# A change to a kernel

A Trainium2 kernel in raw Bass. Each change is traced through the code before it is run; then its result is given, and at the end why.

## The inputs

From the reference program:

~~~python
kernel_name = 'mk_adaln_ffn_d2_seqx_r8_5d3135'
~~~

The reference program's inputs, by name, type and shape:

~~~text
x: float32 [128, 32, 512]
cond_128: float32 [128, 128]
fside_S_0: float32 [32]
L0_cond_W0: float32 [128, 128]
L0_cond_b0: float32 [128]
L0_cond_W1: float32 [128, 128]
L0_cond_b1: float32 [128]
L0_cond_W2: float32 [128, 8]
L0_cond_b2: float32 [8]
L0_cond_weight: float32 [8, 32, 32, 1]
L0_cond_bias_k: float32 [8, 32]
L0_ffn_W_base: float32 [512, 512]
L0_ffn_b_base: float32 [512]
L0_ffn_enc0: float32 [32, 512]
L0_ffn_enc1: float32 [8, 512]
L0_ffn_coefs0: float32 [3, 512, 32]
L0_ffn_coefs1: float32 [3, 512, 8]
L0_ffn_mask0: bool [3, 512, 32]
L0_ffn_mask1: bool [3, 512, 8]
L1_cond_weight: float32 [32, 8, 9]
L1_cond_c_weight: float32 [32, 128]
L1_ffn_w1: float32 [1376, 512]
L1_ffn_w2: float32 [512, 1376]
L1_ffn_w3: float32 [1376, 512]
~~~

## The kernel

This version passes the check below. Parts that the changes do not touch are left out, as marked.

~~~python
import concourse.bass as bass
from concourse import mybir
from contextlib import ExitStack
FP32 = mybir.dt.float32
BF16 = mybir.dt.bfloat16
ALU = mybir.AluOpType
ACT = mybir.ActivationFunctionType
AX = mybir.AxisListType
P = 128
BATCH, CH, H = 128, 32, 512
PH = 4
Q = H // PH
TB = P // CH
TILES = BATCH // TB
KATT = 8
EXPERTS = 3
RANK = 40
GROUPS, TAPS = 4, 9
GC = CH // GROUPS
SLOTS = TAPS + 2 * (PH - 1)
HID = 1376
HK = (HID + P - 1) // P
HL = HID - (HK - 1) * P
CHUNKS = [(0, 464), (464, 464), (928, 448)]
NC = len(CHUNKS)
CW = 464
EGROUPS = [(0, 4), (4, 8), (8, HK)]
COND_OPS = 3 * P + KATT + CH + 2
COND_ROWS = H + CH + KATT
EPS = 1e-5
MAGIC = 12582912.0
U1, U2 = 4, 2
STAGE0 = 21
def build(nc, x, cond_ops, cond_rows, expert_ops, wbT, enc, coefs, masks, fT, convw, fw1, fw3, fw2, out):
    ctx = ExitStack()
    with ctx:
        def sb(name, shape, dt):
            return ctx.enter_context(nc.sbuf_tensor(name, shape, dt))
        def sem(name):
            return ctx.enter_context(nc.semaphore(name))
# ... lines 41 to 44 left out
        step = sb("step", [P, TILES], FP32)
        ident = sb("ident", [P, P], FP32)
        identb = sb("identb", [P, P], BF16)
        wsum = sb("wsum", [P, 3, 2], FP32)
        wtot = sb("wtot", [P, 3, 2], FP32)
        wmean = sb("wmean", [P, 3], FP32)
        whalf = sb("whalf", [P, 2, 3], FP32)
        REGION = 10240
        region = sb("region", [P, REGION], FP32)
        used = [0]
        def cut(n):
            used[0] += n
            assert used[0] <= REGION, used[0]
            return region[:, used[0] - n:used[0]]
        mixw = cut(TILES * P).rearrange("p (t c) -> p t c", t=TILES)
        rows6 = cut(TILES * P // 2).bitcast(BF16)
        weff = cut(PH * H).rearrange("p (r n) -> p r n", r=PH)
        xs = cut(U1 * H).rearrange("p (s r q) -> p s r q", s=U1, r=PH)
        used1 = used[0]
        used[0] = 0
        gate = cut(2 * HID).rearrange("p (s n) -> p s n", s=2)
        g = cut(2 * HID).rearrange("p (s n) -> p s n", s=2)
        gmag = cut(HID)
        gq = cut(HID).bitcast(BF16).rearrange("p (s n) -> p s n", s=2)
        hT = cut(HK * P).bitcast(BF16).rearrange("p (s k c) -> p s k c", s=2, k=HK)
        used[0] = used1
        yT = [sb(f"yT{s}", [P, PH, P], FP32) for s in range(2)]
        x1p = [sb(f"x1p{s}", [P, TB, Q + 2], FP32) for s in range(2)]
        toep = sb("toep", [P, SLOTS, CH], FP32)
        zmax = sb("zmax", [P, P], FP32)
        mraw = sb("mraw", [P, 1], FP32)
        step1 = sb("step1", [P, 1], FP32)
        scale = sb("scale", [P, 2], FP32)
        srep = sb("srep", [P, P], FP32)
        zs = sb("zs", [P, PH, P], FP32)
        neg = sb("neg", [P, HID], BF16)
        ft_sb = x1_all[:, 0:4, :]
        wb_sb = x1_all[:, 4:8, :]
        cf_sb = x1_all[:, 9, 0:EXPERTS * PH * RANK].rearrange("p (e n) -> p e n", e=EXPERTS)
        mcf = x1_all[:, 8, 0:EXPERTS * PH * RANK].rearrange("p (e n) -> p e n", e=EXPERTS)
        cfs = x1_all[:, 10, 0:2 * PH * RANK].rearrange("p (a n) -> p a n", a=2)
        mk_sb = x1_all[:, 15, H // 2:H // 2 + EXPERTS * PH * RANK // 4].bitcast(mybir.dt.uint8).rearrange("p (e n) -> p e n", e=EXPERTS)
# ... lines 87 to 99 left out
        ones1 = x1_all[0:1, 13, 384:512]
        cr_sb = x1_all[0:1, 17:19, :].rearrange("p a n -> p (a n)")[:, 0:COND_ROWS]
        bb_sb, fs_sb, b2_sb = cr_sb[:, 0:H], cr_sb[:, H:H + CH], cr_sb[:, H + CH:COND_ROWS]
        enc_sb = x1_all[0:RANK, 14, :]
        g_sb = x1_all[0:RANK, 11, :]
# ... lines 105 to 111 left out
        bbr = x1_all[0:1, 19:20, :]
        bbs = x1_all[0:1, 20, :].bitcast(BF16)[:, 0:H]
        bbs2 = x1_all[0:1, 20, :].bitcast(BF16)[:, H:2 * H]
        bbs3 = x1_all[0:1, 15, :].bitcast(BF16)
        bb3 = sb("bb3", [P, H], BF16)
        sel = sb("sel", [P, 2, P], BF16)
        stage = x1_all[:, STAGE0:TILES, :].rearrange("p t n -> p (t n)")[:, 0:PH * HID]
        stage2 = x1_all[:, STAGE0:TILES, :].rearrange("p t n -> p (t n)")[:, 0:HK * H]
        ps = ctx.enter_context(nc.psum_tensor("ps", [P, 8, 512], FP32))
        gT = ps[:, 4:7, 0:4 * P // 2].bitcast(BF16)
        ld_cond = sem("ld_cond")
        ld_fold = sem("ld_fold")
        ld_wb = sem("ld_wb")
        ld_rows1 = sem("ld_rows1")
        ld_exp = sem("ld_exp")
        ld_conv = sem("ld_conv")
        ld_rows = sem("ld_rows")
        zeroed = sem("zeroed")
        dve0 = sem("dve0")
        h1_mm, h1_act, h2_mm, h2_act = sem("h1_mm"), sem("h1_act"), sem("h2_mm"), sem("h2_act")
        ctx_mm, logit_mm, exp_act = sem("ctx_mm"), sem("logit_mm"), sem("exp_act")
        attT_mm, aggb_mm, aggw_mm = sem("attT_mm"), sem("aggb_mm"), sem("aggw_mm")
        nmax_done, att_done, attT_done, cb_done = sem("nmax_done"), sem("att_done"), sem("attT_done"), sem("cb_done")
        bb_done, cfs_done, g_mm, g_ev = sem("bb_done"), sem("cfs_done"), sem("g_mm"), sem("g_ev")
        weff_mm, weff_ev, mix_ev, ctx_ev = sem("weff_mm"), sem("weff_ev"), sem("mix_ev"), sem("ctx_ev")
        ld_w = sem("ld_w")
        w_abs = sem("w_abs")
        pool0 = sem("pool0")
# ... lines 140 to 142 left out
        w_free = sem("w_free")
        x_loaded = [sem(f"x_loaded{s}") for s in range(U1)]
        shuffled = [sem(f"shuffled{s}") for s in range(2)]
        yT_mm, yT_ev = sem("yT_mm"), sem("yT_ev")
        x1_mm, x1_done = sem("x1_mm"), sem("x1_done")
        z_mm, zmax_done, zmaxT_mm = sem("z_mm"), sem("zmax_done"), sem("zmaxT_mm")
        mraw_done, step_done, scale_done = sem("mraw_done"), sem("step_done"), sem("scale_done")
        srep_mm, srep_done, zs_done, zq_done = sem("srep_mm"), sem("srep_done"), sem("zs_done"), sem("zq_done")
        steps_kept = sem("steps_kept")
        gpart_done = sem("gpart_done")
        deq_done, rowdeq_done = sem("deq_done"), sem("rowdeq_done")
        up_mm, gate_done, g_done = sem("up_mm"), sem("gate_done"), sem("g_done")
        gmax_done, gstep_done, gscale_done, gdeq_done = sem("gmax_done"), sem("gstep_done"), sem("gscale_done"), sem("gdeq_done")
        gmag_done, gq_done, hT_mm, hT_done = sem("gmag_done"), sem("gq_done"), sem("hT_mm"), sem("hT_done")
        down_mm, y_done, stored = sem("down_mm"), sem("y_done"), sem("stored")
        deq = sb("deq", [P, TILES, 2], FP32)
        rowdeq = sb("rowdeq", [P, 2, 2], FP32)
        gmax = sb("gmax", [P, NC], FP32)
        gst = sb("gst", [P, 2, 4], FP32)
        def weight_parts(w):
# ... lines 163 to 167 left out
            return parts + [(HL, stage2[0:HL, (HK - 1) * H:HK * H], down_q[0:HL, HK - 1, :], H)]
        def mix_copy(copy, oq, j):
            src = ps[CH * oq:CH * oq + CH, 0:2, :].rearrange("p k n -> p (k n)").rearrange(
                "p (g t j) -> p g t j", t=TILES, j=TB)[:, :, :, j]
            dst = mixw[CH * j:CH * j + CH, :, j * CH + oq:(j + 1) * CH:4].rearrange("p t g -> p g t")
            return copy(dst, src)
        block = ctx.enter_context(nc.Block())
        @block.sync
        def _(sp):
            sp.dma_start(co_sb, cond_ops).then_inc(ld_cond, 16)
            sp.dma_start(cr_sb, cond_rows).then_inc(ld_rows1, 16)
            sp.dma_start(eo_sb, expert_ops).then_inc(ld_exp, 16)
            for t in range(U1):
                sp.dma_start(xs[:, t], x[t]).then_inc(x_loaded[t], 16)
            sp.wait_ge(zeroed, 1)
            sp.wait_ge(bb_done, 1)
            for k, part in enumerate((bbs, bbs2, bbs3[:, 0:H])):
                sp.dma_start(bb3[k:k + 1, :], part).then_inc(ld_rows, 16)
            sp.wait_ge(cb_done, 1)
            for a in range(2):
                for k in range(3):
                    sp.dma_start(rows6[3 * a + k:3 * a + k + 1, :].rearrange("p (b o) -> p b o", b=BATCH),
                                 cbs[:, k, a, :]).then_inc(ld_rows, 16)
            def shuffle(k, u):
                d = 2 + u
                s, tile = d % 2, 4 * k + d
                sp.wait_ge(x1_done, tile + 1)
                for b in range(TB):
                    sp.dma_start(x1p[s][:, b, 1:Q + 1],
                                 x1_all[b * CH:(b + 1) * CH, tile, :]).then_inc(shuffled[s], 16)
                if not (isinstance(k, int) and tile + U1 >= TILES):
                    sp.dma_start(xs[:, d % U1], x[tile + U1]).then_inc(x_loaded[d % U1], 16)
# ... lines 200 to 206 left out
            with sp.Fori(0, TILES) as t:
                sp.wait_ge(y_done, t + 1)
                sp.dma_start(out[t], x1_all[:, t, :]).then_inc(stored, 16)
            sp.wait_ge(stored, 16 * TILES)
        @block.gpsimd
        def _(pool):
            n = [0]
            def link(ins):
                n[0] += 1
                ins.then_inc(pool0, 1)
                pool.wait_ge(pool0, n[0])
            nc.gpsimd.memset(bb3[:], 0.0)
            link(nc.gpsimd.memset(rows6, 0.0))
            nc.gpsimd.memset(ones1, 1.0)
            nc.gpsimd.memset(sel[:], 0.0).then_inc(pool0, 1)
            n[0] += 1
            nc.gpsimd.memset(ident[:], 0.0).then_inc(pool0, 1)
            n[0] += 1
            pool.wait_ge(pool0, n[0])
            nc.gpsimd.memset(sel[0:3, 0, :], 1.0)
            link(nc.gpsimd.memset(sel[0:6, 1, :], 1.0))
            nc.gpsimd.memset(sel[0:3, 1, :], 0.0)
            link(nc.gpsimd.affine_select(out=ident[:], in_=ident[:], compare_op=ALU.not_equal, fill=1.0,
                                         base=0, pattern=[[-1, P]], channel_multiplier=1))
            link(nc.gpsimd.memset(toep[:], 0.0))
            link(nc.gpsimd.tensor_copy(identb[:], ident[:]))
            nc.gpsimd.memset(mixw, 0.0)
            nc.gpsimd.memset(x1p[0][:], 0.0)
            nc.gpsimd.memset(x1p[1][:], 0.0)
            link(nc.gpsimd.memset(wsum[:], 0.0))
            nc.gpsimd.nop().then_inc(zeroed, 1)
            above = 0
            for w in range(3):
                pool.wait_ge(w_abs, 2 * (w + 1))
                link(nc.gpsimd.partition_all_reduce(wtot[:, w, :], wsum[:, w, :], P, bass.bass_isa.ReduceOp.add))
                link(nc.gpsimd.tensor_tensor(wmean[:, w:w + 1], wtot[:, w, 0:1], wtot[:, w, 1:2], ALU.add))
# ... lines 243 to 254 left out
        def _(act):
            def weight_load(w):
                src = (fw1, fw3, fw2)[w]
                if w < 2:
                    for r in range(PH):
                        act.dma_start(stage[:, r * HID:(r + 1) * HID], src[:, r, :]).then_inc(ld_w, 16)
                else:
                    full = (HK - 1) * P
                    act.dma_start(stage2[:, 0:(HK - 1) * H].rearrange("p (k n) -> p k n", n=H),
                                  src[0:full, :].rearrange("(k p) n -> p k n", p=P)).then_inc(ld_w, 16)
                    act.dma_start(stage2[0:HL, (HK - 1) * H:HK * H], src[full:HID, :]).then_inc(ld_w, 16)
            def weight_sum(w):
                if w < 2:
                    act.wait_ge(ld_w, 16 * PH * (w + 1))
                    nc.scalar.activation(up_q[w][:].rearrange("p r n -> p (r n)"), stage, ACT.Abs,
                                         accum_out=wsum[:, w, 0:1]).then_inc(w_abs, 2)
                else:
                    act.wait_ge(ld_w, 16 * (2 * PH + 2))
                    nc.scalar.activation(down_q[:, 0:HK - 1, :].rearrange("p k n -> p (k n)"),
                                         stage2[:, 0:(HK - 1) * H], ACT.Abs, accum_out=wsum[:, 2, 0:1]).then_inc(w_abs, 1)
                    nc.scalar.activation(down_q[0:HL, HK - 1, :], stage2[0:HL, (HK - 1) * H:HK * H], ACT.Abs,
                                         accum_out=wsum[0:HL, 2, 1:2]).then_inc(w_abs, 1)
            def weight_signs(w):
                act.wait_ge(w_half, w + 1)
                for rows, src, dst, width in weight_parts(w):
                    nc.scalar.activation(dst, src, ACT.Sign, bias=whalf[0:rows, 1, w:w + 1]).then_inc(w_sign, 1)
                    signs[0] += 1
                    act.wait_ge(w_sign, signs[0])
                    nc.scalar.activation(dst, dst, ACT.Relu).then_inc(w_above, 1)
            signs = [0]
            act.dma_start(cf_sb, coefs).then_inc(ld_fold, 16)
            act.dma_start(mk_sb, masks).then_inc(ld_fold, 16)
            act.dma_start(ft_sb, fT).then_inc(ld_fold, 16)
            act.dma_start(enc_sb, enc).then_inc(ld_fold, 16)
            act.dma_start(wb_sb, wbT).then_inc(ld_wb, 16)
            weight_load(0)
            act.wait_ge(ld_cond, 16)
            act.wait_ge(h1_mm, 1)
            nc.scalar.activation(h1_sb, ps[:, 6, 0:BATCH], ACT.Gelu, bias=b0_sb).then_inc(h1_act, 1)
            act.wait_ge(h2_mm, 1)
            nc.scalar.activation(h2_sb, ps[:, 6, 128:256], ACT.Gelu, bias=b1_sb).then_inc(h2_act, 1)
            act.wait_ge(zeroed, 1)
            for r in range(PH):
                for gr in range(GROUPS):
                    p0 = gr * GC * PH + r
                    act.dma_start(toep[p0:p0 + (GC - 1) * PH + 1:PH, PH - 1 + r:PH - 1 + r + TAPS, gr * GC:(gr + 1) * GC],
                                  convw[gr]).then_inc(ld_conv, 16)
            act.wait_ge(nmax_done, 1)
            nc.scalar.activation(e_sb, ps[:, 7, 0:KATT], ACT.Exp, bias=nmax, accum_out=esum).then_inc(exp_act, 1)
            act.wait_ge(aggw_mm, 1)
            for oq in (2, 3):
                for j in range(TB):
                    mix_copy(nc.scalar.copy, oq, j).then_inc(mix_ev, 1)
            weight_sum(0)
            for w in range(3):
                weight_signs(w)
                if w < 2:
                    act.wait_ge(w_free, w + 1)
                    weight_load(w + 1)
                    weight_sum(w + 1)
            def silu(k, u, c):
                t = 2 * k + u
                c0, width = CHUNKS[c]
                bank = 2 * ((NC * u + c) % 2)
                act.wait_ge(up_mm, NC * t + c + 1)
                if c == 0:
                    act.wait_ge(rowdeq_done, t + 1)
# ... lines 322 to 335 left out
            def act_step(k, u, first=False):
                silu(k, u, 0)
                silu(k, u, 1)
                if not first:
                    evacuate(*((k, 0) if u else (k - 1, 1)))
                silu(k, u, 2)
# ... lines 342 to 348 left out
        def _(dve):
            n = [0]
            def link(ins):
                n[0] += 1
                ins.then_inc(dve0, 1)
                dve.wait_ge(dve0, n[0])
            V = nc.vector
            dve.wait_ge(ld_rows1, 16)
            link(V.tensor_copy(bbs, bb_sb))
            link(V.tensor_tensor(bbr[:, 0, :], bb_sb, bbs, ALU.subtract))
            link(V.tensor_copy(bbs2, bbr[:, 0, :]))
            link(V.tensor_tensor(bbr[:, 0, :], bbr[:, 0, :], bbs2, ALU.subtract))
            V.tensor_copy(bbs3[:, 0:H], bbr[:, 0, :]).then_inc(bb_done, 1)
            dve.wait_ge(ld_fold, 64)
            link(V.tensor_tensor(mcf, cf_sb, mk_sb, ALU.mult))
            link(V.tensor_tensor(cfs[:, 1, :], mcf[:, 0, :], mcf[:, 1, :], ALU.add))
            V.tensor_tensor(cfs[:, 0, :], cfs[:, 1, :], mcf[:, 2, :], ALU.add).then_inc(cfs_done, 1)
            dve.wait_ge(logit_mm, 1)
            V.tensor_reduce(nmax, ps[:, 7, 0:KATT], AX.X, ALU.max, negate=True).then_inc(nmax_done, 1)
            dve.wait_ge(g_mm, 1)
            V.tensor_copy(g_sb, ps[0:RANK, 4, :]).then_inc(g_ev, 1)
            dve.wait_ge(exp_act, 1)
            link(V.reciprocal(einv, esum))
            V.tensor_scalar(att, e_sb, einv, None, ALU.mult).then_inc(att_done, 1)
            dve.wait_ge(attT_mm, 1)
            V.tensor_copy(attT, ps[0:KATT, 7, 128:256]).then_inc(attT_done, 1)
            dve.wait_ge(ld_wb, 16)
            for r in range(PH):
                dve.wait_ge(weff_mm, r + 1)
                V.tensor_tensor(weff[:, r, :], ps[:, r, :], wb_sb[:, r, :], ALU.add).then_inc(weff_ev, 1)
            dve.wait_ge(aggb_mm, 1)
            link(V.tensor_copy(cbv, ps[:, 5, 0:2 * CH]))
            v = cbv.rearrange("p (a n) -> p a n", a=2)
            link(V.tensor_copy(cbs[:, 0], v))
            link(V.tensor_tensor(cbr[:, :, 0:CH], v, cbs[:, 0], ALU.subtract))
            link(V.tensor_copy(cbs[:, 1], cbr[:, :, 0:CH]))
            link(V.tensor_tensor(cbr[:, :, CH:2 * CH], cbr[:, :, 0:CH], cbs[:, 1], ALU.subtract))
            V.tensor_copy(cbs[:, 2], cbr[:, :, CH:2 * CH]).then_inc(cb_done, 1)
            dve.wait_ge(zeroed, 1)
            dve.wait_ge(aggw_mm, 1)
            for oq in (0, 1):
                for j in range(TB):
                    mix_copy(V.tensor_copy, oq, j).then_inc(mix_ev, 1)
            dve.wait_ge(ld_rows, 16 * 9)
            def absmax_z(k, d):
                t = 4 * k + d
                dve.wait_ge(z_mm, t + 1)
                V.tensor_reduce(zmax[:].rearrange("p (b c) -> p b c", b=TB),
                                ps[:, 4 + d % 2, :].rearrange("p (b r c) -> p b c r", b=TB, r=PH),
                                AX.X, ALU.max, apply_absolute_value=True).then_inc(zmax_done, 1)
            def row_scale(k, d):
                t = 4 * k + d
                dve.wait_ge(zmaxT_mm, t + 1)
                V.tensor_reduce(mraw[:], ps[:, 6 + d % 2, 0:P], AX.X, ALU.max).then_inc(mraw_done, 1)
                dve.wait_ge(mraw_done, t + 1)
                V.tensor_scalar(step1[:], mraw[:], EPS, 1.0 / 127.0, ALU.max, ALU.mult).then_inc(step_done, 1)
                dve.wait_ge(step_done, t + 1)
                V.reciprocal(scale[:, d % 2:d % 2 + 1], step1[:]).then_inc(scale_done, 1)
                V.tensor_copy(step[:, bass.ds(t, 1)], step1[:]).then_inc(steps_kept, 1)
            def add_residual(k, d):
                t = 4 * k + d
                dve.wait_ge(x1_mm, t + 1)
                V.tensor_tensor(x1_all[:, t, :], ps[:, 2 + d % 2, :],
                                xs[:, d % U1].rearrange("p r q -> p (r q)"), ALU.add).then_inc(x1_done, 1)
            def evac_y(k, d):
                t = 4 * k + d
                dve.wait_ge(yT_mm, t + 1)
                V.tensor_copy(yT[d % 2][:].rearrange("p r c -> p (r c)"), ps[:, d % 2, :]).then_inc(yT_ev, 1)
            def quantise_z(k, d):
                t = 4 * k + d
                dve.wait_ge(srep_mm, t + 1)
                V.tensor_copy(srep[:], ps[:, 6 + d % 2, 128:256]).then_inc(srep_done, 1)
                dve.wait_ge(srep_done, t + 1)
                V.tensor_tensor(zs[:].rearrange("p r (b c) -> p b r c", b=TB),
                                ps[:, 4 + d % 2, :].rearrange("p (b r c) -> p b r c", b=TB, r=PH),
                                srep[:].rearrange("p (b one c) -> p b one c", b=TB, one=1).to_broadcast([P, TB, PH, CH]),
                                ALU.mult).then_inc(zs_done, 1)
                dve.wait_ge(zs_done, t + 1)
                V.tensor_scalar(zq_all[:, t].rearrange("p r c -> p (r c)"), zs[:].rearrange("p r c -> p (r c)"),
                                MAGIC, MAGIC, ALU.add, ALU.subtract).then_inc(zq_done, 1)
            def dve_step(k, d, b=True, a=True, q=True):
                if q:
                    absmax_z(k, d - 2)
                    row_scale(k, d - 2)
                if b:
                    add_residual(k, d)
                if a:
                    evac_y(k, d + 1)
                if q:
                    quantise_z(k, d - 2)
            evac_y(0, 0)
            dve_step(0, 0, q=False)
            dve_step(0, 1, q=False)
            with dve.Fori(0, 4) as k:
# ... lines 443 to 448 left out
            dve_step(7, 2)
            dve_step(7, 3, a=False)
            dve_step(7, 4, b=False, a=False)
            dve_step(7, 5, b=False, a=False)
            dve.wait_ge(steps_kept, TILES)
            V.tensor_scalar(deq[:, :, 0], step[:], wmean[:, 0:1], None, ALU.mult).then_inc(deq_done, 1)
            V.tensor_scalar(deq[:, :, 1], step[:], wmean[:, 1:2], None, ALU.mult).then_inc(deq_done, 1)
            dve.wait_ge(deq_done, 2)
            def row_factors(k, u):
                t = 2 * k + u
                V.tensor_copy(rowdeq[:, u, :], deq[:, t, :]).then_inc(rowdeq_done, 1)
            def gated(k, u, c):
                t = 2 * k + u
                c0, width = CHUNKS[c]
                bank = 2 * ((NC * u + c) % 2) + 1
                if c == 0:
                    dve.wait_ge(rowdeq_done, t + 1)
                dve.wait_ge(gate_done, NC * t + c + 1)
                if c == 0 and not (isinstance(k, int) and t < 2):
                    dve.wait_ge(gq_done, t - 1)
                V.scalar_tensor_tensor(g[:, u, c0:c0 + width], ps[:, bank, 0:width], rowdeq[:, u, 1:2],
                                       gate[:, u, c0:c0 + width], ALU.mult, ALU.mult).then_inc(g_done, 1)
                dve.wait_ge(g_done, NC * t + c + 1)
                V.tensor_reduce(gmax[:, c:c + 1], g[:, u, c0:c0 + width], AX.X, ALU.max,
                                apply_absolute_value=True).then_inc(gpart_done, 1)
            def quantise_g(k, u):
                t = 2 * k + u
                dve.wait_ge(gpart_done, NC * (t + 1))
                V.tensor_reduce(gst[:, u, 0:1], gmax[:], AX.X, ALU.max).then_inc(gmax_done, 1)
                dve.wait_ge(gmax_done, t + 1)
                V.tensor_scalar(gst[:, u, 1:2], gst[:, u, 0:1], EPS, 1.0 / 127.0, ALU.max, ALU.mult).then_inc(gstep_done, 1)
                dve.wait_ge(gstep_done, t + 1)
                V.reciprocal(gst[:, u, 2:3], gst[:, u, 1:2]).then_inc(gscale_done, 1)
                dve.wait_ge(gscale_done, t + 1)
                if not (isinstance(k, int) and t < 2):
                    dve.wait_ge(hT_mm, NC * (t - 1))
                V.tensor_scalar(gmag, g[:, u, :], gst[:, u, 2:3], MAGIC, ALU.mult, ALU.add).then_inc(gmag_done, 1)
                dve.wait_ge(gmag_done, t + 1)
                V.tensor_scalar(gq[:, u, :], gmag, MAGIC, None, ALU.subtract).then_inc(gq_done, 1)
                V.tensor_scalar(gst[:, u, 3:4], gst[:, u, 1:2], wmean[:, 2:3], None, ALU.mult).then_inc(gdeq_done, 1)
            def finish(k, u):
                t = 2 * k + u
                dve.wait_ge(down_mm, t + 1)
                dve.wait_ge(gdeq_done, t + 1)
                V.scalar_tensor_tensor(x1_all[:, t, :], ps[:, 7, :], gst[:, u, 3:4], x1_all[:, t, :],
                                       ALU.mult, ALU.add).then_inc(y_done, 1)
            def dve_step2(k, u, first=False, last=False):
                for c in range(NC):
                    gated(k, u, c)
                if not last:
                    row_factors(*((k + 1, 0) if u else (k, 1)))
                quantise_g(k, u)
                if not first:
                    finish(*((k, 0) if u else (k - 1, 1)))
            row_factors(0, 0)
            dve_step2(0, 0, first=True)
            dve_step2(0, 1)
            with dve.Fori(1, TILES // 2 - 1) as k:
                dve_step2(k, 0)
# ... lines 508 to 512 left out
        def _(pe):
            mm = nc.tensor.matmul
            pe.wait_ge(ld_cond, 16)
            mm(ps[:, 6, 0:BATCH], w0_sb, cond_sb, start=True, stop=True).then_inc(h1_mm, 1)
            pe.wait_ge(zeroed, 1)
            pe.wait_ge(ld_rows1, 16)
            mm(ps[:, 5, CH:2 * CH], cond_sb, cw_sb, start=True, stop=False)
            mm(ps[:, 5, CH:2 * CH], ones1, fs_sb, start=False, stop=True).then_inc(ctx_mm, 1)
            pe.wait_ge(h1_act, 1)
            mm(ps[:, 6, 128:256], w1c_sb, h1_sb, start=True, stop=True).then_inc(h2_mm, 1)
            pe.wait_ge(cfs_done, 1)
            pe.wait_ge(ld_fold, 64)
            for c in range(PH):
                last = mm(ps[0:RANK, 4, :], cfs[:, 0, c * RANK:(c + 1) * RANK], ft_sb[:, c, :],
                          start=(c == 0), stop=(c == PH - 1))
            last.then_inc(g_mm, 1)
            pe.wait_ge(h2_act, 1)
            mm(ps[:, 7, 0:KATT], h2_sb, w2c_sb, start=True, stop=False)
            mm(ps[:, 7, 0:KATT], ones1, b2_sb, start=False, stop=True).then_inc(logit_mm, 1)
            pe.wait_ge(g_ev, 1)
            for r in range(PH):
                mm(ps[:, r, :], enc_sb[:, r * Q:(r + 1) * Q], g_sb, start=True, stop=True).then_inc(weff_mm, 1)
            pe.wait_ge(att_done, 1)
            nc.tensor.transpose(ps[0:KATT, 7, 128:256], att, ident[:]).then_inc(attT_mm, 1)
            pe.wait_ge(attT_done, 1)
            pe.wait_ge(ld_exp, 16)
            mm(ps[:, 5, 0:CH], attT, bk_sb, start=True, stop=True).then_inc(aggb_mm, 1)
            pe.wait_ge(weff_ev, 2)
            for o4 in range(CH // 4):
                last = mm(ps[:, o4 // 4, (o4 % 4) * BATCH:(o4 % 4 + 1) * BATCH],
                          kw_sb[:, o4 * P:(o4 + 1) * P], attT, start=True, stop=True)
            last.then_inc(aggw_mm, 1)
            pe.wait_ge(mix_ev, 16)
            pe.wait_ge(ld_rows, 16 * 9)
            pe.wait_ge(ld_conv, 16 * PH * GROUPS)
            def mix(k, d):
                t = 4 * k + d
                o = ps[:, d % 2, :]
                pe.wait_ge(x_loaded[d % U1], 16 * (k + d // U1 + 1))
                if not (isinstance(k, int) and t < 2):
                    pe.wait_ge(yT_ev, t - 1)
                rows = rows6[:, bass.ds(t * P, P)].rearrange("p (one c) -> p one c", one=1).to_broadcast([P, PH, P])
                mm(o, sel[:, 0, :], rows, start=True, stop=False)
                for r in range(PH):
                    last = mm(o[:, r * P:(r + 1) * P], xs[:, d % U1, r, :], mixw[:, t, :],
                              start=False, stop=(r == PH - 1))
                last.then_inc(yT_mm, 1)
            def ffn0(k, d):
                t = 4 * k + d
                o = ps[:, 2 + d % 2, :]
                pe.wait_ge(yT_ev, t + 1)
                if not (isinstance(k, int) and t < 2):
                    pe.wait_ge(x1_done, t - 1)
                mm(o, sel[:, 0, :], bb3[:], start=True, stop=False)
                for r in range(PH):
                    last = mm(o, yT[d % 2][:, r, :], weff[:, r, :], start=False, stop=(r == PH - 1))
                last.then_inc(x1_mm, 1)
            def conv(k, d):
                t = 4 * k + d
                o = ps[:, 4 + d % 2, :]
                pe.wait_ge(shuffled[d % 2], 16 * TB * (2 * k + d // 2 + 1))
                rows = rows6[:, bass.ds(t * P, P)].rearrange("p (b one c) -> p b one c", b=TB, one=1)\
                    .to_broadcast([P, TB, PH, CH])
                mm(o, sel[:, 1, :], rows, start=True, stop=False)
                for b in range(TB):
                    for dq in (-1, 0, 1):
                        s0 = 2 * PH - 1 - PH * dq
                        last = mm(o[:, b * P:(b + 1) * P], x1p[d % 2][:, b, 1 + dq:1 + dq + Q],
                                  toep[:, s0:s0 + PH, :].rearrange("p r c -> p (r c)"),
                                  start=False, stop=(b == TB - 1 and dq == 1))
                last.then_inc(z_mm, 1)
            def transpose_max(k, d):
                t = 4 * k + d
                pe.wait_ge(zmax_done, t + 1)
                nc.tensor.transpose(ps[:, 6 + d % 2, 0:P], zmax[:], ident[:]).then_inc(zmaxT_mm, 1)
            def spread_scale(k, d):
                t = 4 * k + d
                pe.wait_ge(scale_done, t + 1)
                nc.tensor.transpose(ps[:, 6 + d % 2, 128:256], scale[:, d % 2:d % 2 + 1].to_broadcast([P, P]),
                                    ident[:]).then_inc(srep_mm, 1)
            def pe_step(k, d, b=True, a=True, c=True, q=True):
                if b:
                    ffn0(k, d)
                if q:
                    transpose_max(k, d - 2)
                if a:
                    mix(k, d + 1)
                if q:
                    spread_scale(k, d - 2)
                if c:
                    conv(k, d - 1)
            mix(0, 0)
            pe_step(0, 0, c=False, q=False)
            pe_step(0, 1, q=False)
            with pe.Fori(0, 7) as k:
                for u in range(U1):
                    pe_step(k, u + 2)
            pe_step(7, 2)
            pe_step(7, 3, a=False)
            pe_step(7, 4, b=False, a=False)
            pe_step(7, 5, b=False, a=False, c=False)
            pe.wait_ge(zq_done, TILES)
            pe.wait_ge(w_free, 3)
            def up(k, u, c):
                t = 2 * k + u
                c0, width = CHUNKS[c]
                bank = 2 * ((NC * u + c) % 2)
                if not (isinstance(k, int) and NC * t + c < 2):
                    pe.wait_ge(g_done, NC * t + c - 1)
                for r in range(PH):
                    for half in range(2):
                        last = mm(ps[:, bank + half, 0:width], zq_all[:, t, r, :],
                                  up_q[half][:, r, c0:c0 + width], start=(r == 0), stop=(r == PH - 1))
                last.then_inc(up_mm, 1)
            def transpose_g(k, u):
                t = 2 * k + u
                pe.wait_ge(gq_done, t + 1)
                for e, (k0, k1) in enumerate(EGROUPS):
                    if not (isinstance(k, int) and t < 1):
                        pe.wait_ge(hT_done, NC * (t - 1) + e + 1)
                    for c in range(k0, k1):
                        w = P if c < HK - 1 else HL
                        last = nc.tensor.transpose(gT[0:w, e, (c - k0) * P:(c - k0 + 1) * P], gq[:, u, c * P:c * P + w], identb[:])
                    last.then_inc(hT_mm, 1)
            def down(k, u):
                t = 2 * k + u
                if not (isinstance(k, int) and t < 1):
                    pe.wait_ge(y_done, t)
                for e, (k0, k1) in enumerate(EGROUPS):
                    pe.wait_ge(hT_done, NC * t + e + 1)
                    for c in range(k0, k1):
                        w = P if c < HK - 1 else HL
                        last = mm(ps[:, 7, :], hT[0:w, u, c, :], down_q[0:w, c, :],
                                  start=(c == 0), stop=(c == HK - 1))
                last.then_inc(down_mm, 1)
            def pe_step2(k, u, first=False):
                before = (k, 0) if u else (k - 1, 1)
                up(k, u, 0)
                up(k, u, 1)
                if not first:
                    transpose_g(*before)
                up(k, u, 2)
                if not first:
                    down(*before)
            pe_step2(0, 0, first=True)
            pe_step2(0, 1)
            with pe.Fori(1, TILES // 2) as k:
                pe_step2(k, 0)
# ... lines 661 to 674 left out
def kernel(**inputs):
# ... lines 676 to 679 left out
    def phase(m):
        return m.reshape(m.shape[:-1] + (Q, PH)).swapaxes(-1, -2).reshape(m.shape)
    def chunked(m):
        return m.reshape(-1, P, m.shape[-1]).transpose(1, 0, 2)
    def per_expert(c0, c1):
        c = np.concatenate([c0, c1], axis=-1)
        return c.reshape(EXPERTS, PH, P, RANK).transpose(2, 0, 1, 3).reshape(P, EXPERTS, PH * RANK)
# ... lines 687 to 704 left out
    for name, m in arrays.items():
        feeds["in_" + name] = np.ascontiguousarray(m)
        args.append(nc.dram_tensor("in_" + name, m.shape, mybir.dt.from_np(m.dtype), kind="ExternalInput").ap())
    args.append(nc.dram_tensor("out", (TILES, P, H), FP32, kind="ExternalOutput").ap())
# ... lines 709 to 713 left out
~~~

## The check

Each version is built for the chip and then run in the instruction-level simulator with its race detector on. The run must end, and the outputs must be finite and agree with the reference within bounds. A version can fail by a data race, a semaphore race, a deadlock, NaN or inf, wrong values, a read of memory that it has not written, or a refusal by the build. The simulator fills memory that was never written with NaN and refuses most reads of bytes that still belong to an earlier tile. The race detector takes semaphore waits and drains, with what follows from them, as order. Queue order serves between TensorE's matmuls and transposes, except in the row-tile case below; on another engine it does not order a compute instruction's write after an earlier compute instruction's read, whatever the distance. It also counts as data races, when nothing orders them, two engines on one PSUM bank and 32-partition quadrant, reads included; two matmuls from different row tiles of one tiling mode into one bank and quadrant; and two Pool instructions in which different Q7 cores both read or both write the same 16 partitions, the cores being counted from each operand's start partition. A wait on an engine's compute instruction covers its earlier compute instructions. Most reads of SBUF or PSUM bytes last written under another tensor's name are refused, padding included.

## Change 1, to the kernel above

~~~diff
--- before.py
+++ after.py
@@ -3,6 +3,7 @@
 from contextlib import ExitStack
 FP32 = mybir.dt.float32
 BF16 = mybir.dt.bfloat16
+FP32R = mybir.dt.float32r
 ALU = mybir.AluOpType
 ACT = mybir.ActivationFunctionType
 AX = mybir.AxisListType
@@ -29,7 +30,8 @@
 COND_ROWS = H + CH + KATT
 EPS = 1e-5
 MAGIC = 12582912.0
-U1, U2 = 4, 2
+U1 = 4
+WEFF_BANKS = (2, 3, 6, 4)
 STAGE0 = 21
 def build(nc, x, cond_ops, cond_rows, expert_ops, wbT, enc, coefs, masks, fT, convw, fw1, fw3, fw2, out):
     ctx = ExitStack()
@@ -49,7 +51,7 @@
         wtot = sb("wtot", [P, 3, 2], FP32)
         wmean = sb("wmean", [P, 3], FP32)
         whalf = sb("whalf", [P, 2, 3], FP32)
-        REGION = 10240
+        REGION = 9664
         region = sb("region", [P, REGION], FP32)
         used = [0]
         def cut(n):
@@ -57,27 +59,25 @@
             assert used[0] <= REGION, used[0]
             return region[:, used[0] - n:used[0]]
         mixw = cut(TILES * P).rearrange("p (t c) -> p t c", t=TILES)
+        neg = cut(HID // 2).bitcast(BF16)
+        xs = cut(U1 * H).rearrange("p (s r q) -> p s r q", s=U1, r=PH)
         rows6 = cut(TILES * P // 2).bitcast(BF16)
-        weff = cut(PH * H).rearrange("p (r n) -> p r n", r=PH)
-        xs = cut(U1 * H).rearrange("p (s r q) -> p s r q", s=U1, r=PH)
-        used1 = used[0]
+        toep = cut(SLOTS * CH).rearrange("p (s c) -> p s c", s=SLOTS)
         used[0] = 0
         gate = cut(2 * HID).rearrange("p (s n) -> p s n", s=2)
         g = cut(2 * HID).rearrange("p (s n) -> p s n", s=2)
         gmag = cut(HID)
         gq = cut(HID).bitcast(BF16).rearrange("p (s n) -> p s n", s=2)
         hT = cut(HK * P).bitcast(BF16).rearrange("p (s k c) -> p s k c", s=2, k=HK)
-        used[0] = used1
-        yT = [sb(f"yT{s}", [P, PH, P], FP32) for s in range(2)]
+        weff = [sb(f"weff{n}", [P, PH, H], FP32R) for n in range(2)]
+        yT = [[sb(f"yT{s}_{n}", [P, PH, P], FP32R) for n in range(2)] for s in range(2)]
         x1p = [sb(f"x1p{s}", [P, TB, Q + 2], FP32) for s in range(2)]
-        toep = sb("toep", [P, SLOTS, CH], FP32)
         zmax = sb("zmax", [P, P], FP32)
         mraw = sb("mraw", [P, 1], FP32)
         step1 = sb("step1", [P, 1], FP32)
         scale = sb("scale", [P, 2], FP32)
         srep = sb("srep", [P, P], FP32)
         zs = sb("zs", [P, PH, P], FP32)
-        neg = sb("neg", [P, HID], BF16)
         ft_sb = x1_all[:, 0:4, :]
         wb_sb = x1_all[:, 4:8, :]
         cf_sb = x1_all[:, 9, 0:EXPERTS * PH * RANK].rearrange("p (e n) -> p e n", e=EXPERTS)
@@ -120,12 +120,14 @@
         ps = ctx.enter_context(nc.psum_tensor("ps", [P, 8, 512], FP32))
         gT = ps[:, 4:7, 0:4 * P // 2].bitcast(BF16)
         ld_cond = sem("ld_cond")
+        ld_coef = sem("ld_coef")
         ld_fold = sem("ld_fold")
         ld_wb = sem("ld_wb")
         ld_rows1 = sem("ld_rows1")
         ld_exp = sem("ld_exp")
         ld_conv = sem("ld_conv")
         ld_rows = sem("ld_rows")
+        consts = sem("consts")
         zeroed = sem("zeroed")
         dve0 = sem("dve0")
         h1_mm, h1_act, h2_mm, h2_act = sem("h1_mm"), sem("h1_act"), sem("h2_mm"), sem("h2_act")
@@ -133,6 +135,7 @@
         attT_mm, aggb_mm, aggw_mm = sem("attT_mm"), sem("aggb_mm"), sem("aggw_mm")
         nmax_done, att_done, attT_done, cb_done = sem("nmax_done"), sem("att_done"), sem("attT_done"), sem("cb_done")
         bb_done, cfs_done, g_mm, g_ev = sem("bb_done"), sem("cfs_done"), sem("g_mm"), sem("g_ev")
+        weff_sum, weff_high = sem("weff_sum"), sem("weff_high")
         weff_mm, weff_ev, mix_ev, ctx_ev = sem("weff_mm"), sem("weff_ev"), sem("mix_ev"), sem("ctx_ev")
         ld_w = sem("ld_w")
         w_abs = sem("w_abs")
@@ -143,19 +146,20 @@
         w_free = sem("w_free")
         x_loaded = [sem(f"x_loaded{s}") for s in range(U1)]
         shuffled = [sem(f"shuffled{s}") for s in range(2)]
+        yhigh_done = sem("yhigh_done")
         yT_mm, yT_ev = sem("yT_mm"), sem("yT_ev")
         x1_mm, x1_done = sem("x1_mm"), sem("x1_done")
         z_mm, zmax_done, zmaxT_mm = sem("z_mm"), sem("zmax_done"), sem("zmaxT_mm")
+        mixw_zeroed = sem("mixw_zeroed")
         mraw_done, step_done, scale_done = sem("mraw_done"), sem("step_done"), sem("scale_done")
         srep_mm, srep_done, zs_done, zq_done = sem("srep_mm"), sem("srep_done"), sem("zs_done"), sem("zq_done")
         steps_kept = sem("steps_kept")
         gpart_done = sem("gpart_done")
-        deq_done, rowdeq_done = sem("deq_done"), sem("rowdeq_done")
+        rowdeq_done = sem("rowdeq_done")
         up_mm, gate_done, g_done = sem("up_mm"), sem("gate_done"), sem("g_done")
         gmax_done, gstep_done, gscale_done, gdeq_done = sem("gmax_done"), sem("gstep_done"), sem("gscale_done"), sem("gdeq_done")
         gmag_done, gq_done, hT_mm, hT_done = sem("gmag_done"), sem("gq_done"), sem("hT_mm"), sem("hT_done")
         down_mm, y_done, stored = sem("down_mm"), sem("y_done"), sem("stored")
-        deq = sb("deq", [P, TILES, 2], FP32)
         rowdeq = sb("rowdeq", [P, 2, 2], FP32)
         gmax = sb("gmax", [P, NC], FP32)
         gst = sb("gst", [P, 2, 4], FP32)
@@ -177,9 +181,20 @@
             sp.dma_start(co_sb, cond_ops).then_inc(ld_cond, 16)
             sp.dma_start(cr_sb, cond_rows).then_inc(ld_rows1, 16)
             sp.dma_start(eo_sb, expert_ops).then_inc(ld_exp, 16)
-            for t in range(U1):
+            sp.dma_start(cf_sb, coefs).then_inc(ld_coef, 16)
+            sp.dma_start(mk_sb, masks).then_inc(ld_coef, 16)
+            sp.dma_start(xs[:, 0], x[0]).then_inc(x_loaded[0], 16)
+            sp.dma_start(ft_sb, fT).then_inc(ld_fold, 16)
+            sp.dma_start(enc_sb, enc).then_inc(ld_fold, 16)
+            sp.dma_start(wb_sb, wbT).then_inc(ld_wb, 16)
+            for t in range(1, U1):
                 sp.dma_start(xs[:, t], x[t]).then_inc(x_loaded[t], 16)
             sp.wait_ge(zeroed, 1)
+            for r in range(PH):
+                for gr in range(GROUPS):
+                    p0 = gr * GC * PH + r
+                    sp.dma_start(toep[p0:p0 + (GC - 1) * PH + 1:PH, PH - 1 + r:PH - 1 + r + TAPS, gr * GC:(gr + 1) * GC],
+                                 convw[gr]).then_inc(ld_conv, 16)
             sp.wait_ge(bb_done, 1)
             for k, part in enumerate((bbs, bbs2, bbs3[:, 0:H])):
                 sp.dma_start(bb3[k:k + 1, :], part).then_inc(ld_rows, 16)
@@ -215,22 +230,19 @@
                 n[0] += 1
                 ins.then_inc(pool0, 1)
                 pool.wait_ge(pool0, n[0])
+            nc.gpsimd.memset(ones1, 1.0)
+            link(nc.gpsimd.memset(ident[:], 0.0))
+            link(nc.gpsimd.affine_select(out=ident[:], in_=ident[:], compare_op=ALU.not_equal, fill=1.0,
+                                         base=0, pattern=[[-1, P]], channel_multiplier=1))
+            nc.gpsimd.nop().then_inc(consts, 1)
             nc.gpsimd.memset(bb3[:], 0.0)
-            link(nc.gpsimd.memset(rows6, 0.0))
-            nc.gpsimd.memset(ones1, 1.0)
-            nc.gpsimd.memset(sel[:], 0.0).then_inc(pool0, 1)
-            n[0] += 1
-            nc.gpsimd.memset(ident[:], 0.0).then_inc(pool0, 1)
-            n[0] += 1
-            pool.wait_ge(pool0, n[0])
+            nc.gpsimd.memset(rows6.bitcast(FP32), 0.0)
+            nc.gpsimd.memset(toep, 0.0)
+            link(nc.gpsimd.memset(sel[:], 0.0))
             nc.gpsimd.memset(sel[0:3, 0, :], 1.0)
             link(nc.gpsimd.memset(sel[0:6, 1, :], 1.0))
             nc.gpsimd.memset(sel[0:3, 1, :], 0.0)
-            link(nc.gpsimd.affine_select(out=ident[:], in_=ident[:], compare_op=ALU.not_equal, fill=1.0,
-                                         base=0, pattern=[[-1, P]], channel_multiplier=1))
-            link(nc.gpsimd.memset(toep[:], 0.0))
-            link(nc.gpsimd.tensor_copy(identb[:], ident[:]))
-            nc.gpsimd.memset(mixw, 0.0)
+            nc.gpsimd.tensor_copy(identb[:], ident[:])
             nc.gpsimd.memset(x1p[0][:], 0.0)
             nc.gpsimd.memset(x1p[1][:], 0.0)
             link(nc.gpsimd.memset(wsum[:], 0.0))
@@ -282,29 +294,22 @@
                     act.wait_ge(w_sign, signs[0])
                     nc.scalar.activation(dst, dst, ACT.Relu).then_inc(w_above, 1)
             signs = [0]
-            act.dma_start(cf_sb, coefs).then_inc(ld_fold, 16)
-            act.dma_start(mk_sb, masks).then_inc(ld_fold, 16)
-            act.dma_start(ft_sb, fT).then_inc(ld_fold, 16)
-            act.dma_start(enc_sb, enc).then_inc(ld_fold, 16)
-            act.dma_start(wb_sb, wbT).then_inc(ld_wb, 16)
-            weight_load(0)
             act.wait_ge(ld_cond, 16)
             act.wait_ge(h1_mm, 1)
             nc.scalar.activation(h1_sb, ps[:, 6, 0:BATCH], ACT.Gelu, bias=b0_sb).then_inc(h1_act, 1)
             act.wait_ge(h2_mm, 1)
             nc.scalar.activation(h2_sb, ps[:, 6, 128:256], ACT.Gelu, bias=b1_sb).then_inc(h2_act, 1)
-            act.wait_ge(zeroed, 1)
-            for r in range(PH):
-                for gr in range(GROUPS):
-                    p0 = gr * GC * PH + r
-                    act.dma_start(toep[p0:p0 + (GC - 1) * PH + 1:PH, PH - 1 + r:PH - 1 + r + TAPS, gr * GC:(gr + 1) * GC],
-                                  convw[gr]).then_inc(ld_conv, 16)
             act.wait_ge(nmax_done, 1)
             nc.scalar.activation(e_sb, ps[:, 7, 0:KATT], ACT.Exp, bias=nmax, accum_out=esum).then_inc(exp_act, 1)
+            weight_load(0)
+            act.wait_ge(mixw_zeroed, 1)
             act.wait_ge(aggw_mm, 1)
             for oq in (2, 3):
                 for j in range(TB):
                     mix_copy(nc.scalar.copy, oq, j).then_inc(mix_ev, 1)
+            for r in range(PH):
+                act.wait_ge(weff_sum, r + 1)
+                nc.scalar.copy(weff[0][:, r, :], wb_sb[:, r, :]).then_inc(weff_high, 1)
             weight_sum(0)
             for w in range(3):
                 weight_signs(w)
@@ -353,29 +358,25 @@
                 ins.then_inc(dve0, 1)
                 dve.wait_ge(dve0, n[0])
             V = nc.vector
-            dve.wait_ge(ld_rows1, 16)
-            link(V.tensor_copy(bbs, bb_sb))
-            link(V.tensor_tensor(bbr[:, 0, :], bb_sb, bbs, ALU.subtract))
-            link(V.tensor_copy(bbs2, bbr[:, 0, :]))
-            link(V.tensor_tensor(bbr[:, 0, :], bbr[:, 0, :], bbs2, ALU.subtract))
-            V.tensor_copy(bbs3[:, 0:H], bbr[:, 0, :]).then_inc(bb_done, 1)
-            dve.wait_ge(ld_fold, 64)
+            def evac_y(k, d):
+                t = 4 * k + d
+                high, low = (yT[d % 2][n][:].rearrange("p r c -> p (r c)") for n in range(2))
+                dve.wait_ge(yT_mm, t + 1)
+                V.tensor_copy(high, ps[:, d % 2, :]).then_inc(yhigh_done, 1)
+                dve.wait_ge(yhigh_done, t + 1)
+                V.tensor_tensor(low, ps[:, d % 2, :], high.bitcast(FP32), ALU.subtract).then_inc(yT_ev, 1)
+            V.memset(mixw, 0.0).then_inc(mixw_zeroed, 1)
+            dve.wait_ge(ld_coef, 32)
             link(V.tensor_tensor(mcf, cf_sb, mk_sb, ALU.mult))
             link(V.tensor_tensor(cfs[:, 1, :], mcf[:, 0, :], mcf[:, 1, :], ALU.add))
             V.tensor_tensor(cfs[:, 0, :], cfs[:, 1, :], mcf[:, 2, :], ALU.add).then_inc(cfs_done, 1)
             dve.wait_ge(logit_mm, 1)
             V.tensor_reduce(nmax, ps[:, 7, 0:KATT], AX.X, ALU.max, negate=True).then_inc(nmax_done, 1)
-            dve.wait_ge(g_mm, 1)
-            V.tensor_copy(g_sb, ps[0:RANK, 4, :]).then_inc(g_ev, 1)
             dve.wait_ge(exp_act, 1)
             link(V.reciprocal(einv, esum))
             V.tensor_scalar(att, e_sb, einv, None, ALU.mult).then_inc(att_done, 1)
             dve.wait_ge(attT_mm, 1)
             V.tensor_copy(attT, ps[0:KATT, 7, 128:256]).then_inc(attT_done, 1)
-            dve.wait_ge(ld_wb, 16)
-            for r in range(PH):
-                dve.wait_ge(weff_mm, r + 1)
-                V.tensor_tensor(weff[:, r, :], ps[:, r, :], wb_sb[:, r, :], ALU.add).then_inc(weff_ev, 1)
             dve.wait_ge(aggb_mm, 1)
             link(V.tensor_copy(cbv, ps[:, 5, 0:2 * CH]))
             v = cbv.rearrange("p (a n) -> p a n", a=2)
@@ -384,11 +385,28 @@
             link(V.tensor_copy(cbs[:, 1], cbr[:, :, 0:CH]))
             link(V.tensor_tensor(cbr[:, :, CH:2 * CH], cbr[:, :, 0:CH], cbs[:, 1], ALU.subtract))
             V.tensor_copy(cbs[:, 2], cbr[:, :, CH:2 * CH]).then_inc(cb_done, 1)
-            dve.wait_ge(zeroed, 1)
+            dve.wait_ge(mixw_zeroed, 1)
             dve.wait_ge(aggw_mm, 1)
             for oq in (0, 1):
                 for j in range(TB):
                     mix_copy(V.tensor_copy, oq, j).then_inc(mix_ev, 1)
+            dve.wait_ge(ld_rows1, 16)
+            link(V.tensor_copy(bbs, bb_sb))
+            link(V.tensor_tensor(bbr[:, 0, :], bb_sb, bbs, ALU.subtract))
+            link(V.tensor_copy(bbs2, bbr[:, 0, :]))
+            link(V.tensor_tensor(bbr[:, 0, :], bbr[:, 0, :], bbs2, ALU.subtract))
+            V.tensor_copy(bbs3[:, 0:H], bbr[:, 0, :]).then_inc(bb_done, 1)
+            dve.wait_ge(g_mm, 1)
+            V.tensor_copy(g_sb, ps[0:RANK, 4, :]).then_inc(g_ev, 1)
+            dve.wait_ge(ld_wb, 16)
+            for r in range(PH):
+                dve.wait_ge(weff_mm, r + 1)
+                V.tensor_tensor(wb_sb[:, r, :], ps[:, WEFF_BANKS[r], :], wb_sb[:, r, :], ALU.add).then_inc(weff_sum, 1)
+            evac_y(0, 0)
+            for r in range(PH):
+                dve.wait_ge(weff_high, r + 1)
+                V.tensor_tensor(weff[1][:, r, :], wb_sb[:, r, :], weff[0][:, r, :].bitcast(FP32),
+                                ALU.subtract).then_inc(weff_ev, 1)
             dve.wait_ge(ld_rows, 16 * 9)
             def absmax_z(k, d):
                 t = 4 * k + d
@@ -410,10 +428,6 @@
                 dve.wait_ge(x1_mm, t + 1)
                 V.tensor_tensor(x1_all[:, t, :], ps[:, 2 + d % 2, :],
                                 xs[:, d % U1].rearrange("p r q -> p (r q)"), ALU.add).then_inc(x1_done, 1)
-            def evac_y(k, d):
-                t = 4 * k + d
-                dve.wait_ge(yT_mm, t + 1)
-                V.tensor_copy(yT[d % 2][:].rearrange("p r c -> p (r c)"), ps[:, d % 2, :]).then_inc(yT_ev, 1)
             def quantise_z(k, d):
                 t = 4 * k + d
                 dve.wait_ge(srep_mm, t + 1)
@@ -436,7 +450,6 @@
                     evac_y(k, d + 1)
                 if q:
                     quantise_z(k, d - 2)
-            evac_y(0, 0)
             dve_step(0, 0, q=False)
             dve_step(0, 1, q=False)
             with dve.Fori(0, 4) as k:
@@ -449,14 +462,10 @@
             dve_step(7, 2)
             dve_step(7, 3, a=False)
             dve_step(7, 4, b=False, a=False)
-            dve_step(7, 5, b=False, a=False)
-            dve.wait_ge(steps_kept, TILES)
-            V.tensor_scalar(deq[:, :, 0], step[:], wmean[:, 0:1], None, ALU.mult).then_inc(deq_done, 1)
-            V.tensor_scalar(deq[:, :, 1], step[:], wmean[:, 1:2], None, ALU.mult).then_inc(deq_done, 1)
-            dve.wait_ge(deq_done, 2)
             def row_factors(k, u):
                 t = 2 * k + u
-                V.tensor_copy(rowdeq[:, u, :], deq[:, t, :]).then_inc(rowdeq_done, 1)
+                V.tensor_scalar(rowdeq[:, u, :], wmean[:, 0:2], step[:, bass.ds(t, 1)], None,
+                                ALU.mult).then_inc(rowdeq_done, 1)
             def gated(k, u, c):
                 t = 2 * k + u
                 c0, width = CHUNKS[c]
@@ -500,7 +509,10 @@
                 quantise_g(k, u)
                 if not first:
                     finish(*((k, 0) if u else (k - 1, 1)))
+            dve.wait_ge(steps_kept, TILES - 1)
             row_factors(0, 0)
+            dve_step(7, 5, b=False, a=False)
+            dve.wait_ge(steps_kept, TILES)
             dve_step2(0, 0, first=True)
             dve_step2(0, 1)
             with dve.Fori(1, TILES // 2 - 1) as k:
@@ -514,37 +526,35 @@
             mm = nc.tensor.matmul
             pe.wait_ge(ld_cond, 16)
             mm(ps[:, 6, 0:BATCH], w0_sb, cond_sb, start=True, stop=True).then_inc(h1_mm, 1)
-            pe.wait_ge(zeroed, 1)
+            pe.wait_ge(consts, 1)
             pe.wait_ge(ld_rows1, 16)
             mm(ps[:, 5, CH:2 * CH], cond_sb, cw_sb, start=True, stop=False)
             mm(ps[:, 5, CH:2 * CH], ones1, fs_sb, start=False, stop=True).then_inc(ctx_mm, 1)
             pe.wait_ge(h1_act, 1)
             mm(ps[:, 6, 128:256], w1c_sb, h1_sb, start=True, stop=True).then_inc(h2_mm, 1)
-            pe.wait_ge(cfs_done, 1)
-            pe.wait_ge(ld_fold, 64)
-            for c in range(PH):
-                last = mm(ps[0:RANK, 4, :], cfs[:, 0, c * RANK:(c + 1) * RANK], ft_sb[:, c, :],
-                          start=(c == 0), stop=(c == PH - 1))
-            last.then_inc(g_mm, 1)
             pe.wait_ge(h2_act, 1)
             mm(ps[:, 7, 0:KATT], h2_sb, w2c_sb, start=True, stop=False)
             mm(ps[:, 7, 0:KATT], ones1, b2_sb, start=False, stop=True).then_inc(logit_mm, 1)
-            pe.wait_ge(g_ev, 1)
-            for r in range(PH):
-                mm(ps[:, r, :], enc_sb[:, r * Q:(r + 1) * Q], g_sb, start=True, stop=True).then_inc(weff_mm, 1)
             pe.wait_ge(att_done, 1)
             nc.tensor.transpose(ps[0:KATT, 7, 128:256], att, ident[:]).then_inc(attT_mm, 1)
             pe.wait_ge(attT_done, 1)
             pe.wait_ge(ld_exp, 16)
             mm(ps[:, 5, 0:CH], attT, bk_sb, start=True, stop=True).then_inc(aggb_mm, 1)
-            pe.wait_ge(weff_ev, 2)
             for o4 in range(CH // 4):
                 last = mm(ps[:, o4 // 4, (o4 % 4) * BATCH:(o4 % 4 + 1) * BATCH],
                           kw_sb[:, o4 * P:(o4 + 1) * P], attT, start=True, stop=True)
             last.then_inc(aggw_mm, 1)
+            pe.wait_ge(cfs_done, 1)
+            pe.wait_ge(ld_fold, 32)
+            for c in range(PH):
+                last = mm(ps[0:RANK, 4, :], cfs[:, 0, c * RANK:(c + 1) * RANK], ft_sb[:, c, :],
+                          start=(c == 0), stop=(c == PH - 1))
+            last.then_inc(g_mm, 1)
+            pe.wait_ge(g_ev, 1)
+            for r in range(PH):
+                mm(ps[:, WEFF_BANKS[r], :], enc_sb[:, r * Q:(r + 1) * Q], g_sb, start=True, stop=True).then_inc(weff_mm, 1)
             pe.wait_ge(mix_ev, 16)
             pe.wait_ge(ld_rows, 16 * 9)
-            pe.wait_ge(ld_conv, 16 * PH * GROUPS)
             def mix(k, d):
                 t = 4 * k + d
                 o = ps[:, d % 2, :]
@@ -565,7 +575,9 @@
                     pe.wait_ge(x1_done, t - 1)
                 mm(o, sel[:, 0, :], bb3[:], start=True, stop=False)
                 for r in range(PH):
-                    last = mm(o, yT[d % 2][:, r, :], weff[:, r, :], start=False, stop=(r == PH - 1))
+                    for n, (yn, wn) in enumerate(((0, 0), (0, 1), (1, 0))):
+                        last = mm(o, yT[d % 2][yn][:, r, :], weff[wn][:, r, :],
+                                  start=False, stop=(r == PH - 1 and n == 2))
                 last.then_inc(x1_mm, 1)
             def conv(k, d):
                 t = 4 * k + d
@@ -602,7 +614,9 @@
                 if c:
                     conv(k, d - 1)
             mix(0, 0)
+            pe.wait_ge(weff_ev, PH)
             pe_step(0, 0, c=False, q=False)
+            pe.wait_ge(ld_conv, 16 * PH * GROUPS)
             pe_step(0, 1, q=False)
             with pe.Fori(0, 7) as k:
                 for u in range(U1):
@@ -610,8 +624,7 @@
             pe_step(7, 2)
             pe_step(7, 3, a=False)
             pe_step(7, 4, b=False, a=False)
-            pe_step(7, 5, b=False, a=False, c=False)
-            pe.wait_ge(zq_done, TILES)
+            pe.wait_ge(zq_done, TILES - 1)
             pe.wait_ge(w_free, 3)
             def up(k, u, c):
                 t = 2 * k + u
@@ -645,16 +658,19 @@
                         last = mm(ps[:, 7, :], hT[0:w, u, c, :], down_q[0:w, c, :],
                                   start=(c == 0), stop=(c == HK - 1))
                 last.then_inc(down_mm, 1)
-            def pe_step2(k, u, first=False):
+            def pe_step2(k, u):
                 before = (k, 0) if u else (k - 1, 1)
                 up(k, u, 0)
                 up(k, u, 1)
-                if not first:
-                    transpose_g(*before)
+                transpose_g(*before)
                 up(k, u, 2)
-                if not first:
-                    down(*before)
-            pe_step2(0, 0, first=True)
+                down(*before)
+            up(0, 0, 0)
+            transpose_max(7, 3)
+            up(0, 0, 1)
+            spread_scale(7, 3)
+            up(0, 0, 2)
+            pe.wait_ge(zq_done, TILES)
             pe_step2(0, 1)
             with pe.Fori(1, TILES // 2) as k:
                 pe_step2(k, 0)
~~~

### Trace

1. Hunks in order.
- Names and sizes: adds `FP32R` and `WEFF_BANKS = (2, 3, 6, 4)`; `REGION` goes from 10240 to 9664.
- Region cuts: mixw, neg, xs, rows6, toep share the region; `weff` and `yT` become high/low FP32R pairs outside it.
- Semaphores: adds ld_coef, consts, weff_sum, weff_high, yhigh_done, mixw_zeroed; drops deq_done, and with it the tensor `deq`.
- SP: takes over the coef, mask, fT, enc, wbT and toep loads.
- Pool: makes ones1 and ident first, then `consts`; the mixw memset leaves; `zeroed` stays last.
- ACT: `wait_ge(zeroed, 1)` and the toep DMAs go; weight_load(0) moves after Exp; weff_high copies are added before weight_sum(0).
- DVE: mixw memset first; bias split, g copy and weff sums move after the mix copies; evac_y splits; row_factors uses step directly; the phase 2 handover changes.
- PE: waits consts instead of zeroed; attention and aggregation precede the fold; three matmuls per r in ffn0; the tile 31 scale work is interleaved with up(0,0,·).

2. Do the cuts fit? First set: mixw 0..4096, neg ..4784, xs ..6832, rows6 ..8880, toep (15*32 = 480) ..9360. Second set: gate ..2752, g ..5504, gmag ..6880, gq ..8256, hT (11*128) ..9664. Both stay within `REGION = 9664`.

3. SBUF total per partition. The declarations of x1_all, zq_all, up_q and down_q are left out; their uses suggest 65536, 32768, 22016 and 11264 bytes. Adding region 38656, weff 16384, yT 8192, x1p 4160 and about 5.7 KB of smaller tensors gives near 205 KB, that is about 204,800 bytes against about 212,800 usable. There is no sign of overflow, though part of that total is inferred.

4. Does phase 2 overwrite live region data? gate lies on mixw; ACT writes it after up_mm, and PE issues up(0,0,0) after mix(31). The Trainium skill says matmuls complete in program order, so the mixw reads are over. g and gmag lie on xs, last read by add_residual(31) in `dve_step(7, 3, a=False)`; zq_done 31 is a later DVE increment, and PE waits `zq_done, TILES - 1` before up. hT lies on rows6 and toep, last read by conv(31), which precedes up on PE. neg's users are in the left-out Pool lines; PE also waits `w_free, 3`. No fault shows here.

5. Can the handover deadlock? DVE waits steps_kept 31, writes rowdeq for tile 0, then runs absmax_z(31) and row_scale(31). PE runs up(0,0,0), transpose_max(7,3), up(0,0,1), spread_scale(7,3), and only then up(0,0,2), which waits g_done 1. gated(0,0,0) follows quantise_z(31), whose srep_mm 32 has already been issued. No cycle forms. Banks: up uses 0,1 then 2,3; tile 31's z is in bank 5 and its transposes in bank 7. transpose_g (banks 4..6) and down (bank 7) follow `zq_done, TILES`. That closes the bank question.

6. Prologue banks. aggw writes banks 0,1, with no earlier user. Weff matmuls use 2, 3, 6, 4. Bank 6 was read by the Gelus, and PE has waited h2_act. Bank 4 was read by the g_sb copy, and g_ev is waited. ACT and DVE mix copies read banks 0,1 in partitions 64..127 and 0..63, so in different quadrants. mix(0,0) writes bank 0 after mix_ev 16 (8 from each engine). ffn0(0) and conv(0) follow `weff_ev, PH`, hence the weff_sum reads too.

7. Does evac_y(0,0) placed between weff_sum and weff_ev hang? It needs mix(0,0), which needs mix_ev 16 and ld_rows 144. bb_done and cb_done are both signalled earlier on DVE, and the ACT mix copies come before the weff_high copies. PE waits weff_ev only after mix(0,0). It proceeds.

8. High/low arithmetic: high is written as FP32R, low is source minus high, and ffn0 uses (0,0), (0,1), (1,0) for each r. The last stop is r=3, n=2. Only the low-by-low product is lost. Both operands of each such matmul are FP32R, and the bias matmul is a separate bf16 pair. yT[s] is rewritten at t+2 after yT_mm, which follows ffn0(t) on PE.

9. Who still needs `zeroed`? Its cover was toep, rows6, bb3, sel, identb, x1p, ones1, ident, mixw and wsum.

10. That leaves wsum. Pool runs `link(nc.gpsimd.memset(wsum[:], 0.0))`, then the nop that increments zeroed. ACT runs weight_sum(0): `nc.scalar.activation(..., ACT.Abs, accum_out=wsum[:, w, 0:1])`, which writes wsum[:, 0, 0]. The removed ACT wait was the direct order. Does another chain supply it? ACT's waits before that instruction are ld_cond, h1_mm, h2_mm, nmax_done, mixw_zeroed, aggw_mm, weff_sum 1..4 and ld_w 64.

11. Following each back:
- ld_cond is an SP load issued before SP's zeroed wait; ld_w is ACT's own DMA, issued after Exp.
- h1_mm, h2_mm, nmax_done and aggw_mm reach PE's `consts`, ld_rows1, ld_exp, and DVE and ACT work. consts is incremented before the wsum memset.
- mixw_zeroed is DVE's first instruction.
- weff_sum needs ld_wb, weff_mm, g_ev, cfs_done (from ld_coef) and ld_fold. All those loads are issued before `sp.wait_ge(zeroed, 1)`.
- DVE's first wait that implies zeroed is evac_y(0,0), through PE's ld_rows wait. It comes after the fourth weff_sum, and ACT waits nothing from beyond it before weight_sum(0).

So no chain passes through zeroed. The Pool memset and the ACT accumulator write hit the same bytes with nothing between them.

12. Could Pool's own later wait order the pair? `pool.wait_ge(w_abs, 2)` comes after the memset and orders the reduce after ACT's write; it says nothing about the memset against that write. Whatever the likely timing, two engines write wsum[:, 0, 0:1] unordered. The Trainium skill's overview calls unsynchronised access to one memory by independent engines a real hazard.

13. row_factors: wmean is [P,2] and step[:, t] is a per-partition scalar, so it yields the same two products. Step column 0 is covered by steps_kept. DVE's order after wmean depends on left-out lines and is not judged.

14. Weighing. Space, banks, handover and arithmetic show no fault. The wsum write is unordered on every schedule, from the removed ACT wait, and is met early. The forecast is a data race between Pool's memset of wsum and ACT's accumulator output in weight_sum(0).

Verdict before the run: it fails with a data race (chance of passing: 5 in 100).

### Result

The version failed with a data race.

~~~text
RaceCondition: Single-core race (core 0)
WRITE(wsum) without proper synchronization with prior op WRITE(wsum) which is Pool instruction #19, but this WRITE is only synchronized with Pool instructions through #8.
Prior Instruction I-341 :  PL Memset out=[dt.float32@wsum_set:[[6, 128], [1, 6]]] mode=Const constant=0  update:S[pool0]++1
Current Instruction I-485 : ACT Activation out=[dt.bfloat16@up_q0_set:[[5504, 128], [1, 5504]], dt.float32@wsum_set:[[6, 128], [1, 1]]] in=[dt.float32@x1_all_set+10752:[[16384, 128], [1, 5504]], 0, 1, 0] func=ActivationFunctionType.Abs  update:S[w_abs]+=2
~~~

## Trying a fix

Steps 10 to 12 already found this fault. The prior Pool instruction #19, I-341, is the linked `wsum` memset; the current I-485 is ACT's Abs with `accum_out` into `wsum[:, 0, 0:1]`. ACT is synchronized only through Pool #8, short of that memset. The deleted `act.wait_ge(zeroed, 1)` has to return.

~~~diff
--- before.py
+++ after.py
@@ -311,4 +311,5 @@
                 act.wait_ge(weff_sum, r + 1)
                 nc.scalar.copy(weff[0][:, r, :], wb_sb[:, r, :]).then_inc(weff_high, 1)
+            act.wait_ge(zeroed, 1)
             weight_sum(0)
             for w in range(3):
~~~

Pool increments `zeroed` after waiting for the `wsum` memset, so the restored wait orders it before every accumulator write to `wsum` on ACT. Nothing Pool does before `zeroed` needs ACT, so no cycle forms, and SP keeps the toep loads. No count or space changes. The remaining risk is a fault that the stopped run hid: the FP32R high and low products, `neg` inside the region with users in left-out lines, or the phase 2 handover. The traced orders hold, so a pass is likely. Chance of passing: 84 in 100.

The patched version passed the check.

The pass confirms the cause: with `act.wait_ge(zeroed, 1)` back before `weight_sum(0)`, no race is reported, and the hidden faults that the forecast allowed for did not appear; the patched version was not run on a chip. The patch cures the fault and keeps the whole change. It gives up only a start of `weight_sum(0)` before Pool's constants are done. Clearing `wsum` before the `consts` increment would likely also serve.

## Why change 1 failed

The deciding rule, which the check applies, is that two engines writing the same bytes need a semaphore wait, or a chain of them, between the writes. The Trainium skill's overview calls such unsynchronised access a real hazard. Before the change, the wait that guarded ACT's toep DMAs also covered the weight sum, later in ACT's program. On a chip a memset landing after the accumulator write would erase the weight sum and spoil `wmean`; how likely that timing is was not run.

The trace in hindsight. The forecast was right, by the true cause; steps 10 to 12 hold. Step 4 is false in "g and gmag lie on xs": by step 2's offsets g covers 2752..5504, so it lies on mixw, neg and the start of xs, and gmag covers 5504..6880, on xs and the first 48 words of rows6. Step 4 also never places gq, 6880..8256, on rows6. Step 13 misstates a shape: `wmean` is declared [P, 3], and it is the operand `wmean[:, 0:2]` that is [P, 2]; the two products are as it says. Step 3 inferred four left-out declarations; the message bears out its sizes for x1_all and for `up_q0`, one of the two up_q tensors. The neg users in step 4 and the wmean order in step 13 rest on left-out lines. The patched version's pass settles the space, handover and deadlock doubts for the build and the simulator only.

To carry over. When work moves from one engine to another and its wait goes along, list every later instruction on the old engine that the wait also covered, accumulator outputs included, and trace each remaining wait back to the initialising write.
